# A change to a kernel

A Trainium2 kernel in raw Bass. Each change is traced through the code before it is run; then its result is given, and at the end why.

## The inputs

From the reference program:

~~~python
kernel_name = 'mk_recurrent_d2_jaxref_r8_7bb7ac'
~~~

The reference program's inputs, by name, type and shape:

~~~text
L0_attn_x: float32 [2, 1024, 128]
L0_attn_Wqkv: float32 [128, 384]
L0_attn_bqkv: float32 [384]
L0_attn_Wproj: float32 [128, 128]
L0_attn_bproj: float32 [128]
L0_ffn_norm_gamma: float32 [128]
L0_ffn_slot_norm_gamma: float32 [128]
L0_ffn_slot_embeds: float32 [8, 64, 128]
L0_ffn_w1: float32 [8, 128, 512]
L0_ffn_b1: float32 [8, 512]
L0_ffn_w2: float32 [8, 512, 128]
L0_ffn_b2: float32 [8, 128]
L1_attn_w_qkv: float32 [384, 128]
L1_attn_b_qkv: float32 [384]
L1_attn_w_out: float32 [128, 128]
L1_attn_b_out: float32 [128]
L1_ffn_wg: float32 [128, 16]
L1_ffn_bg: float32 [16]
L1_ffn_w1: float32 [16, 128, 32]
L1_ffn_b1: float32 [16, 32]
L1_ffn_w2: float32 [16, 32, 128]
L1_ffn_b2: float32 [16, 128]
L1_ffn_gamma: float32 [128]
L1_ffn_beta: float32 [128]
~~~

## The kernel

This version passes the check below. Parts that the changes do not touch are left out, as marked.

~~~python
from contextlib import ExitStack
import concourse.bass as bass
import numpy as np
# ... lines 4 to 9 stand in the diff
AX = mybir.AxisListType
P = 128
B, T, E = 2, 1024, 128
NT = B * T // P
TB = T // P
H, D = 16, 8
HG = 4
# ... lines 17 to 31 stand in the diff
LN_EPS = 1e-5
NE0, SL0, HID0 = 8, 64, 512
# ... lines 34 to 43 left out
UNITS, STEP = [], []
for half in range(2):
    first = 4 * half
# ... lines 47 to 50 left out
    STEP.append((len(UNITS), 4, half, [first], (0,)))
    UNITS += [[(first, h, q, 512, 0)] for h in range(HG)]
# ... lines 53 to 59 stand in the diff
HALF_END = [max(n for n in range(NS) if STEP[n][2] == half) for half in range(2)]
PATTERN = [[(i, 0, 512)] for i in (4, 5, 6, 7)] + [
# ... lines 62 to 64 left out
NM = 2 * len(PATTERN)
def place(step, head, j):
    first, count = STEP[step][0], STEP[step][1]
    for u in range(first, first + count):
        for piece in UNITS[u]:
            if piece[0] == j and piece[1] == head:
                return u, piece
# ... lines 72 to 78 stand in the diff
    "xT": (0.46, "A", (("ACT", 0.6),)), "v": (0.9, "A", (("ACT", 0.6),)), "qk": (0.88, "D", (("DVE", 2.25),)),
    "xrT": (0.46, "A", (("ACT", 0.6),)), "embT": (0.46, "A", (("ACT", 0.6),)),
# ... lines 81 to 87 left out
    "stat": (0, "", (("DVE", 2.8),)), "embstat": (0, "", (("DVE", 9.5),)),
    "emb": (0, "", (("POOL", 6.0),)),
# ... lines 90 to 100 stand in the diff
def cost(what):
    kind, arg = what[0], what[1:]
# ... lines 103 to 116 left out
def needs(what):
    kind, arg = what[0], what[1:]
    L, c = (arg + (0, 0))[:2]
# ... lines 120 to 124 left out
    if kind == "norm":
        return [("root", L, c)]
# ... lines 127 to 142 stand in the diff
        return [("norm", 0, L, 3)]
    if kind == "xrT":
# ... lines 145 to 204 left out
        return [("z", L, 3)]
    if kind == "lnroot":
# ... lines 207 to 235 stand in the diff
    if kind == "out":
        return [("pvout", n, u)] + ([("heads",) + divmod(n // GB - 1, 2)] if n >= GB else [])
# ... lines 238 to 249 left out
def streams():
    made = []
    for L in range(2):
# ... lines 253 to 259 stand in the diff
    made.append([("lt", u) for u in range(B * NB0)])
    made.append([("diag", u) for u in range(B * NB0)])
    made.append([w for u in range(B * NB0) for w in (("disp", u, 0), ("disp", u, 1), ("slot", u, 0), ("slot", u, 1))])
# ... lines 263 to 272 left out
        w for k in range(ROUNDS) for w in (("count", k), ("total", k))] + [("limit",), ("offs",)])
    made.append([("hid1", c, f) for c in range(4) for f in range(FC1)])
# ... lines 275 to 281 stand in the diff
    made.append([("mask", n, s) for n in groups for s in range(NS) if STEP[s][4]])
    made.append([("pv", n, s) for n in groups for s in range(NS)])
# ... lines 284 to 290 left out
def schedule():
    rows = streams()
    price, tail, users, follows = {}, {}, {}, {}
    for row in rows:
        for k, what in enumerate(row):
            price[what] = cost(what)
            follows[what] = row[k + 1] if k + 1 < len(row) else None
            for w in needs(what):
                users.setdefault(w, []).append(what)
# ... lines 300 to 305 stand in the diff
        if follows[what]:
            ends.append(max([pe] + [us for _, us in takers]) + tail[follows[what]])
        return max(ends, default=0.0)
    stack = list(price)
    while stack:
        what = stack[-1]
        left = [w for w in users.get(what, []) + [follows[what]] * bool(follows[what]) if w not in tail]
        if left:
            stack += left
# ... lines 315 to 321 stand in the diff
    waiting = [row[::-1] for row in rows]
    tiling, burst = None, None
    while any(waiting):
        ready = []
        for row in waiting:
            if not row or any(w not in done for w in needs(row[-1])):
                continue
            what = row[-1]
            kind = what[0]
# ... lines 331 to 342 stand in the diff
            placed = max(idle, key=lambda r: tail[r[1]])
# ... lines 344 to 350 stand in the diff
        kind = what[0]
        pe, ring, takers = price[what]
# ... lines 353 to 363 left out
        done[what] = end
        if kind in GELU:
# ... lines 366 to 368 left out
CELL, UNIT, NTH = {}, {}, {}
for what in ORDER:
    if cost(what)[1] == "A":
        CELL[what] = len(CELL)
    elif cost(what)[1] == "D":
        UNIT[what] = len(UNIT)
    NTH[what] = 1 + sum(w[0] == what[0] for w in NTH)
def summed(n, step):
    return n * NS + step + 1
def refine(eng, own, src, guess, work):
    for _ in range(3):
        own.link(eng.tensor_tensor(work, guess, guess, ALU.mult))
        own.link(eng.tensor_tensor(work, work, src, ALU.mult))
        own.link(eng.tensor_scalar(work, work, -0.5, 1.5, ALU.mult, ALU.add))
        own.link(eng.tensor_tensor(guess, guess, work, ALU.mult))
def normalise(eng, src, dst, mv, scale, tiles):
    for t in tiles:
        last = eng.tensor_scalar(dst[:, t, :], src[:, t, :], mv[:, t, 0:1], scale[:, t:t + 1], ALU.subtract, ALU.mult)
    return last
class Chain:
    def __init__(self, eng, sem):
        self.eng, self.sem, self.n = eng, sem, 0
    def link(self, ins):
        self.n += 1
        ins.then_inc(self.sem, 1)
        self.eng.wait_ge(self.sem, self.n)
def wait(eng, sem, value):
    if not isinstance(value, int) or value > 0:
        eng.wait_ge(sem, value)
def block_kernel(nc, a, out):
    ctx = ExitStack()
    with ctx:
        def sb(name, shape, dt=F32):
# ... lines 402 to 409 stand in the diff
        rot = sb("rot", [P, 2, T])
        gate = sb("gate", [P, NT, E])
        ident = sb("ident", [P, P])
        identb = sb("identb", [P, P], BF16)
        maskq = sb("maskq", [P, P], BF16)
        stat = sb("stat", [P, 7, 16])
        root = sb("root", [P, 2, 3, NT])
# ... lines 417 to 422 left out
        wv = sb("wv", [P, E])
        wp = sb("wp", [P, E])
# ... lines 425 to 438 stand in the diff
        attT = sb("attT", [P, 2, BANK])
        outT = sb("outT", [P, 2, BANK])
# ... lines 441 to 448 stand in the diff
        pick = sb("pick", [P, 4])
# ... lines 450 to 456 stand in the diff
        slotsT = F[:, 6144:7168].rearrange("p (b c) -> p b c", b=B)
        semb = F[:, 7168:7680].rearrange("p (k d) -> p k d", k=NB0)
        semT = F[:, 7680:8192]
# ... lines 460 to 473 left out
        before = F[:, 4480:4608]
# ... lines 475 to 486 left out
        ps = ctx.enter_context(nc.psum_tensor("ps", [P, 8, BANK], F32))
        def bank(n):
            return ps[:, n, :]
# ... lines 490 to 493 left out
        s_xin = [sem(f"x_in{c}") for c in range(4)]
        s_ident, s_masks, s_rot = sem("identity_in"), sem("masks_in"), sem("rotation_in")
        s_wA, s_wB, s_bv = sem("projection_weights"), sem("output_weights"), sem("value_bias")
        s_emb_in, s_f0 = sem("slots_in"), sem("soft_weights")
        s_we = [sem(f"expert_weights{s}") for s in range(4)]
        s_f1 = sem("routed_weights")
        s_pad, s_ones = sem("value_padding"), sem("key_ones")
        s_units_full = sem("units_full")
        s_units_read = [sem(f"units_read{s}") for s in range(2)]
# ... lines 503 to 514 stand in the diff
        s_logit, s_es, s_route, s_count = sem("logits"), sem("logit_exps"), sem("route"), sem("count")
        s_limit, s_taken, s_lnstat, s_ln = sem("limit"), sem("taken"), sem("z_moments"), sem("z_scaled")
        s_dve, s_pool = sem("vector_own"), sem("pool_own")
        s_out = sem("out_stored")
        block = ctx.enter_context(nc.Block())
        @block.sync
        def _(sp):
# ... lines 522 to 527 left out
            sp.dma_start(semb, a["slot_emb"]).then_inc(s_emb_in, 16)
            sp.dma_start(gam0[:, :, :], a["gam0"]).then_inc(s_f0, 16)
            sp.dma_start(b1c[:, :, :], a["b1_0"]).then_inc(s_f0, 16)
            sp.dma_start(b2b, a["b2_0"]).then_inc(s_f0, 16)
            for what in ORDER:
                kind, arg = what[0], what[1:]
                if kind == "store":
                    L, c = arg
                    b, half = divmod(c, 2)
# ... lines 537 to 575 stand in the diff
                        sp.wait_ge(s_cells_full, CELL["slot", B * NB0 - 1, 1] + 1)
                    else:
                        sp.wait_ge(s_units_full, UNIT["eo", (e - 4) // 2] + 1)
                    sp.dma_start(w1s[:, e % 4, :], a["w1_0"][:, e, :]).then_inc(s_we[e % 4], 16)
                    sp.dma_start(w2s[:, e % 4], a["w2_0"][:, e]).then_inc(s_we[e % 4], 16)
                elif kind == "ldwA":
                    last = UNIT["qk", 0, 3, 1]
                    sp.wait_ge(s_units_read[last % 2], last // 2 + 1)
# ... lines 584 to 590 left out
                elif kind == "ldf1":
                    sp.wait_ge(s_cells_read, CELL["mix", NT - 1] + 1)
                    for dst, name in ((wg, "wg"), (bgb, "bgb"), (rw1, "rw1"), (rw2, "rw2"), (rb1, "rb1"), (rb2, "rb2"),
                                      (gam1, "gam1"), (bet1, "bet1"), (blocksum, "blocksum"), (before, "before"),
                                      (rank, "rank"), (steps, "steps"), (spread, "spread")):
                        sp.dma_start(dst, a[name]).then_inc(s_f1, 16)
                elif kind == "res":
                    c, = arg
                    b, half = divmod(c, 2)
                    sp.wait_ge(s_added, NTH["add", 1, c])
                    sp.dma_start(out[b, half * BANK:half * BANK + BANK, :].rearrange("(i p) e -> p i e", p=P),
                                 x[:, 4 * c:4 * c + 4, :]).then_inc(s_out, 16)
            sp.wait_ge(s_out, 64)
        @block.gpsimd
# ... lines 605 to 636 stand in the diff
                elif kind == "emb":
                    pool.wait_ge(s_embstat, 1)
                    refine(pool, own, *(eroot[:, n, :] for n in range(3)))
                    for k in range(NB0):
                        last = pool.tensor_scalar(semb[:, k, :], semb[:, k, :], eroot[:, 1, k:k + 1], None, ALU.mult)
                    own.link(last)
                    pool.tensor_tensor(semb, semb, gam0[:, 1:2, :].to_broadcast([P, NB0, E]), ALU.mult).then_inc(s_emb, 1)
                elif kind == "xr":
# ... lines 645 to 647 left out
                    pool.wait_ge(s_norm, NTH["norm", 0, c, 3])
                    for t in range(4 * c, 4 * c + 4):
                        last = pool.tensor_scalar(xr[:, t, :], xn[:, t, :], root[:, 1, 1, t:t + 1], None, ALU.mult)
# ... lines 651 to 663 stand in the diff
                    slot = first % RING
                    pool.wait_ge(s_cells_read, CELL["exp", n, first + number - 1] + 1)
# ... lines 666 to 668 left out
                                                  channel_multiplier=-1)
                    last.then_inc(s_masked, 1)
# ... lines 671 to 680 stand in the diff
                    if L or b:
                        pool.wait_ge(s_cells_full, CELL[("attT",) + divmod(4 * L + 2 * b - 1, 4)] + 1)
                    pool.tensor_tensor(att[:, :, :, :], raw[:, :, :, :, 0:D].rearrange("p i g h c -> p (i g h) c"),
                                       rden[:, :, :, :].rearrange("p i g h -> p (i g h)").unsqueeze(2).to_broadcast(
                                           [P, TB * GB * HG, D]), ALU.mult).then_inc(s_heads, 1)
# ... lines 686 to 709 left out
        def _(act):
            for dst, name, done in ((ident, "ident", s_ident), (wqk, "wqk0", s_wA), (wv, "wv0", s_wA), (bqk, "bqk0", s_wA),
                                    (identb, "identb", s_masks), (maskq, "maskq", s_masks),
                                    (wp, "wp0", s_wB), (bpb, "bpb0", s_wB), (bv, "bv", s_bv)):
                act.dma_start(dst[:], a[name]).then_inc(done, 16)
            for what in ORDER:
                kind, arg = what[0], what[1:]
                at = 4 + CELL.get(what, 0) % 3
                pair = 2 * (UNIT.get(what, 0) % 2)
                if kind in ("xT", "xrT"):
                    c = arg[-1]
                    act.wait_ge(s_cells_full, CELL[what] + 1)
                    act.activation(xnT[:, BANK * c:BANK * c + BANK], bank(at), ACT.Copy).then_inc(s_cells_read, 1)
# ... lines 723 to 745 stand in the diff
                    act.activation(dispT[:, u % 2, :], two_banks(pair).rearrange("p n c -> p (n c)"), ACT.Exp,
                                   bias=stat[:, 2, u:u + 1], accum_out=stat[:, 3, u:u + 1]
                                   ).then_inc(s_units_read[pair // 2], 1)
                elif kind == "disp":
                    u, half = arg
                    act.wait_ge(s_cells_full, CELL[what] + 1)
                    act.activation(disp[:, u % 2, 4 * half:4 * half + 4, :].rearrange("p i c -> p (i c)"), bank(at), ACT.Copy
                                   ).then_inc(s_cells_read, 1)
                elif kind == "slot":
                    b, k = divmod(arg[0], NB0)
                    first = P * k + SL0 * arg[1]
# ... lines 757 to 800 left out
                elif kind == "hid1":
# ... lines 802 to 805 left out
                    act.activation(rhid[:, FC1 * (c % 2) + f, :], bank(at), ACT.Gelu, bias=rb1[:, f:f + 1]
                                   ).then_inc(s_cells_read, 1)
                elif kind == "exp":
                    n, u = arg
                    act.wait_ge(s_cells_full, CELL[what] + 1)
                    if n * NU + u >= RING:
                        act.wait_ge(s_pv, summed_steps(n * NU + u - RING))
                    act.activation(probs[:, u % RING, :], bank(at), ACT.Exp, scale=SCALE).then_inc(s_cells_read, 1)
                elif kind == "shift":
# ... lines 815 to 821 stand in the diff
                    n, half = arg
                    act.wait_ge(s_pv, summed(n, HALF_END[half]))
                    act.activation(outT[:, half, :], bank(7), ACT.Copy).then_inc(s_outT, 1)
                elif kind == "out":
                    n, half = arg
                    act.wait_ge(s_cells_full, CELL[what] + 1)
                    wait(act, s_heads, n // GB)
# ... lines 829 to 832 left out
        def _(dve):
# ... lines 834 to 844 left out
            def routes(part):
                logit, soft, low, pick1, pick2, tmp = sc
# ... lines 847 to 866 left out
                else:
# ... lines 868 to 873 left out
                    own.link(dve.tensor_scalar(both, both, float(B), None, ALU.mult))
# ... lines 875 to 880 stand in the diff
                unit = UNIT.get(what, 0)
                pair = 2 * (unit % 2)
                if kind == "stat":
                    L, c = arg
                    kinds, four = slice(0, 1 if L else 2), slice(4 * c, 4 * c + 4)
                    if L:
                        dve.wait_ge(s_added, NTH["add", 0, c])
# ... lines 888 to 896 left out
                elif kind == "root" and arg[0] == 0:
                    L, c = arg
                    four = slice(4 * c, 4 * c + 4)
                    dve.wait_ge(s_stat, NTH["stat", L, c])
                    refine(dve, own, *(root[:, :, n, four] for n in range(3)))
                elif kind == "norm" and arg[0] == 0:
                    L, c, k = arg
                    normalise(dve, x, xn, mv, root[:, 0, 1, :], range(4 * c + k, 4 * c + k + 1)).then_inc(s_norm, 1)
                elif kind == "qk":
                    L, c, n = arg
# ... lines 907 to 923 stand in the diff
                    own.link(dve.tensor_tensor(eroot[:, 0, :], emv[:, :, 0], emv[:, :, 0], ALU.mult))
                    own.link(dve.tensor_tensor(eroot[:, 0, :], eroot[:, 0, :], emv[:, :, 1], ALU.add))
                    own.link(dve.tensor_scalar(eroot[:, 0, :], eroot[:, 0, :], 1e-24 / E, None, ALU.max))
                    guess(eroot[:, 1, :], eroot[:, 0, :]).then_inc(s_embstat, 1)
                elif kind == "lt":
                    u, = arg
                    dve.wait_ge(s_units_full, unit + 1)
# ... lines 931 to 1035 left out
                elif kind == "max":
                    heads, pattern = 2 * (arg[1] % 2), arg[1] // 2
# ... lines 1038 to 1041 left out
                    dst = maxes[:, heads:heads + 2]
                    if pattern < 4:
                        src, dst = both, dst[:, :, 4 + pattern, 0]
                    elif pattern < 6:
                        i = 2 + 4 * (pattern - 4)
                        src, dst = both.rearrange("p h (n c) -> p h n c", n=2), dst[:, :, i:i + 2, 1]
                    else:
                        src = both.rearrange("p h (n c) -> p h n c", n=4)
                        dst = dst[:, :, 1:TB:2, 2] if pattern == 6 else dst[:, :, 4 * (pattern - 7):4 * (pattern - 7) + 4, 3]
# ... lines 1051 to 1060 left out
        def _(pe):
            def mm(out_, lhsT, rhs, first=True, last=True):
                return pe.matmul(out_, lhsT, rhs, start=first, stop=last)
            for what in ORDER:
                kind, arg = what[0], what[1:]
                cell, unit = CELL.get(what, 0), UNIT.get(what, 0)
                at, pair = 4 + cell % 3, 2 * (unit % 2)
# ... lines 1068 to 1130 left out
                elif kind == "eo":
                    k, = arg
                    pe.wait_ge(s_cells_read, CELL["hid", 2 * k + 1] + 1)
                    for b in range(B):
                        for c in range(HC0):
                            for e in (2 * k, 2 * k + 1):
                                low = SL0 * (e % 2)
# ... lines 1138 to 1200 left out
                elif kind == "hid1":
# ... lines 1202 to 1207 left out
                    last.then_inc(s_cells_full, 1)
                elif kind == "z":
                    c, k = arg
                    pe.wait_ge(s_cells_read, CELL["hid1", c, FC1 - 1] + 1)
                    b, i = divmod(4 * c + k, TB)
                    for f in range(FC1):
                        mm(quarter(pair, 0), rhid[:, FC1 * (c % 2) + f, P * k:P * k + P], rw2[:, f, :], f == 0, False)
                    q, half = divmod(i, 2)
# ... lines 1216 to 1223 stand in the diff
                            mm(bank(pair + k).rearrange("p (n c) -> p n c", n=4), identb[:, :],
# ... lines 1225 to 1254 stand in the diff
                    if diagonal:
                        pe.wait_ge(s_masked, NTH["mask", n, step])
# ... lines 1257 to 1263 stand in the diff
                    n, half = arg
                    pe.wait_ge(s_outT, 2 * n + half + 1)
                    for i in range(4):
                        last = pe.transpose(quarter(at, i), outT[:, half, P * i:P * i + P], ident[:, :])
                    last.then_inc(s_cells_full, 1)
# ... lines 1269 to 1298 left out
    for L in range(2):
# ... lines 1300 to 1345 left out
~~~

## The check

Each version is built for the chip and then run in the instruction-level simulator with its race detector on. The run must end, and the outputs must be finite and agree with the reference within bounds. A version can fail by a data race, a semaphore race, a deadlock, NaN or inf, wrong values, a read of memory that it has not written, or a refusal by the build. The simulator fills memory that was never written with NaN and refuses most reads of bytes that still belong to an earlier tile. The race detector takes semaphore waits and drains, with what follows from them, as order. Queue order serves between TensorE's matmuls and transposes, except in the row-tile case below; on another engine it does not order a compute instruction's write after an earlier compute instruction's read, whatever the distance. It also counts as data races, when nothing orders them, two engines on one PSUM bank and 32-partition quadrant, reads included; two matmuls from different row tiles of one tiling mode into one bank and quadrant; and two Pool instructions in which different Q7 cores both read or both write the same 16 partitions, the cores being counted from each operand's start partition. A wait on an engine's compute instruction covers its earlier compute instructions. Most reads of SBUF or PSUM bytes last written under another tensor's name are refused, padding included.

## Change 1, to the kernel above

~~~diff
--- before.py
+++ after.py
@@ -4,6 +4,7 @@
 from concourse import mybir
 F32 = mybir.dt.float32
 BF16 = mybir.dt.bfloat16
+F32R = mybir.dt.float32r
 I32 = mybir.dt.int32
 ALU = mybir.AluOpType
 ACT = mybir.ActivationFunctionType
@@ -17,15 +18,16 @@
 GB = H // HG
 NG = B * GB
 SCALE = float(D) ** -0.5
-TERMS = 9
-KR = TERMS * D
-KM = KR + 2
-MR = 4 * D
+KR = 4 * D
+KM = KR + 3
+TILE = 64
+HALF_MASK = -(1 << 12)
 VC = D + 1
 VP = 32
-QUERY_COPIES = ((0, 0, 2), (2, 0, 3))
-KEY_COPIES = ((0, 0, 3), (3, 0, 2), (5, 1, 1), (6, 0, 1))
+QUERY_COPIES = (slice(0, 4, 2), slice(1, 4, 2))
+KEY_COPIES = (slice(0, 2), slice(2, 4))
 STORES = 16 * (len(QUERY_COPIES) + len(KEY_COPIES))
+LOADED = 3
 NEG = -1.0e30
 FLOOR = -3.0e38
 BANK = 512
@@ -53,7 +55,7 @@
     STEP.append((len(UNITS), 4, half, [first + 1, first + 3], (0, 384)))
     UNITS += [[(first + 1, h, q + 128, 384, 0), (first + 3, h, q + 384, 128, 384)] for h in range(HG)]
     STEP.append((len(UNITS), 2, half, [first + 2], (0, 256)))
-    UNITS += [[(first + 2, h, q + 256, 256, 0), (first + 2, h + 1, q + 256, 256, 256)] for h in (0, 2)]
+    UNITS += [[(first + 2, h, q + 256, 256, 0), (first + 2, h + 2, q + 256, 256, 256)] for h in range(2)]
 NU = len(UNITS)
 RING = NU // 3
 NS = len(STEP)
@@ -72,7 +74,7 @@
 def summed_steps(unit):
     n, u = divmod(unit, NU)
     return n * NS + next(k for k in range(NS) if u < STEP[k][0] + STEP[k][1]) + 1
-HOP, TILING, COLUMN, COLUMN4, LAND, SLACK = 0.2, 0.1, 0.000425, 0.0017, 4.0, 0.0
+HOP, TILING, COLUMN, COLUMN4, LAND, FIRST = 0.2, 0.1, 0.000425, 0.0017, 4.0, 3.0
 ENGINES = ("PE", "ACT", "DVE", "POOL", "SP")
 GELU = ("hid", "hid1")
 COST = {
@@ -90,11 +92,11 @@
     "diag": (0, "", (("DVE", 0.2), ("POOL", 2.0))), "rs": (0, "", (("DVE", 0.2),)), "heads": (0, "", (("DVE", 1.0), ("POOL", 2.0))),
     "routes": (0, "", (("DVE", 2.3),)), "count": (0, "", (("DVE", 1.7),)), "limit": (0, "", (("DVE", 2.2),)),
     "lnstat": (0, "", (("DVE", 2.8),)), "lnroot": (0, "", (("POOL", 2.4),)), "ln": (0, "", (("POOL", 1.6),)), "top": (0, "", (("DVE", 0.3), ("POOL", 0.5))),
-    "high": (0, "", (("ACT", 0.63),)), "middle": (0, "", (("ACT", 0.63),)), "silu": (0, "", (("ACT", 3.7),)),
+    "high": (0, "", (("DVE", 0.5),)), "silu": (0, "", (("ACT", 3.7),)),
     "es": (0, "", (("ACT", 0.4),)), "pvout": (0, "", (("ACT", 0.6),)),
-    "sum": (0, "", (("POOL", 1.27),)), "left": (0, "", (("POOL", 1.16),)), "low": (0, "", (("POOL", 1.16),)),
-    "xr": (0, "", (("POOL", 3.7),)), "vg": (0, "", (("POOL", 0.46),)), "add": (0, "", (("POOL", 2.6),)),
-    "store": (0, "", (("SP", 4.0),)), "ldmax": (0, "", (("SP", 1.3),)), "ldexp": (0, "", (("SP", 4.0),)),
+    "sum": (0, "", (("POOL", 1.27),)), "low": (0, "", (("POOL", 1.16),)),
+    "xr": (0, "", (("POOL", 3.7),)), "add": (0, "", (("POOL", 2.6),)),
+    "store": (0, "", (("SP", 2.4),)), "ld": (0, "", (("SP", 2.4),)),
     "ldw": (0, "", (("SP", 1.3),)), "ldwA": (0, "", (("SP", 2.0),)), "ldwB": (0, "", (("SP", 2.0),)),
     "ldf1": (0, "", (("SP", 8.0),)), "res": (0, "", (("SP", 0.7),)),
 }
@@ -127,16 +129,17 @@
     if kind == "xT":
         return [("norm", L, c, 3)]
     if kind == "v":
-        return [("xT", L, c)] + ([("vg", 4 * (c // 2) + 3), ("ldwA",)] if L else [])
+        return [("xT", L, c)] + ([("pv", GB * (c // 2) + GB - 1, NS - 1), ("ldwA",)] if L else [])
     if kind == "qk":
-        before = (L, c - 1) if c else (L - 1, 3)
-        return [("v", L, c)] + ([("low",) + before + (arg[2],)] if before[0] >= 0 else [])
+        before = c - 2 if c >= 2 else c + 2
+        made = [("store", L if c >= 2 else L - 1, before)] if L or c >= 2 else []
+        return [("v", L, c)] + made + ([("sum", L, c - 1, arg[2])] if c else [("sum", L - 1, 3, arg[2])] if L else [])
     if kind == "sum":
         return [("qk",) + arg]
     if kind == "high":
-        return [("sum",) + arg] + ([("store", L, c - 2)] if c >= 2 else [("store", 0, c + 2)] if L else [])
-    if kind in ("left", "middle", "low"):
-        return [({"left": "high", "middle": "left", "low": "middle"}[kind],) + arg]
+        return [("sum",) + arg]
+    if kind == "low":
+        return [("high",) + arg]
     if kind == "store":
         return [("low", L, c, 0), ("low", L, c, 1)]
     if kind == "xr":
@@ -207,29 +210,25 @@
         return [("lnstat", L)]
     if kind == "ln":
         return [("lnroot", L)]
-    if kind == "ldmax":
+    if kind == "ld":
         return [("store", n // NG, 2 * (n // GB % 2) + 1), ("store", n // NG, 2 * (n // GB % 2))] + (
-            [("max", n - 2, NM - 1)] if n >= 2 else [])
-    if kind == "ldexp":
-        return [("ldmax", n)] + ([("exp", n - 2, NU - 1)] if n >= 2 else [])
-    if kind == "vg":
-        return [("v", n // NG, 2 * (n // GB % 2) + k) for k in range(2)] + ([("pv", n - 2, NS - 1)] if n >= 2 else [])
+            [("max", n - LOADED, NM - 1), ("exp", n - LOADED, NU - 1)] if n >= LOADED else [])
     if kind == "max":
-        return [("ldmax", n)]
+        return [("ld", n)]
     if kind == "top":
-        return [("max", n, NM - 1)] + ([("shift", n - 1)] if n else [])
+        return [("max", n, NM - 1)] + ([("shift", n - 2)] if n >= 2 else [])
     if kind == "shift":
-        return [("top", n)] + ([("exp", n - 2, NU - 1)] if n >= 2 else []) + ([("exp", n - 1, 0)] if n else [])
+        return [("top", n)] + ([("exp", n - 1, 0)] if n else [])
     if kind == "exp":
         unit = n * NU + u - RING
-        return ([("shift", n), ("ldexp", n)] if u == 0 else []) + (
+        return ([("shift", n)] if u == 0 else []) + (
             [("pv",) + divmod(summed_steps(unit) - 1, NS)] if unit >= 0 else [])
     if kind == "mask":
         return [("exp", n, STEP[u][0] + STEP[u][1] - 1)]
     if kind == "pv":
         start = u in (0, HALF_END[0] + 1)
         return [("mask", n, u) if STEP[u][4] else ("exp", n, STEP[u][0] + STEP[u][1] - 1)] + (
-            [("vg", n)] if u == 0 else []) + (
+            [("v", n // NG, 2 * (n // GB % 2) + k) for k in range(2)] if u == 0 else []) + (
             [("pvout", n, 0) if u else ("pvout", n - 1, 1)] if start and (n or u) else [])
     if kind == "pvout":
         return [("pv", n, HALF_END[u])] + ([("out", n - 1, u)] if n else [])
@@ -253,7 +252,7 @@
         for c in range(4):
             made.append([("stat", L, c), ("root", L, c)] + [("norm", L, c, k) for k in range(4)] + [
                 ("xT", L, c), ("v", L, c), ("qk", L, c, 0), ("qk", L, c, 1)])
-            made += [[(kind, L, c, n) for kind in ("sum", "high", "left", "middle", "low")] for n in range(2)]
+            made += [[(kind, L, c, n) for kind in ("sum", "high", "low")] for n in range(2)]
         made.append([("store", L, c) for c in range(4)])
     made += [[("xr", c), ("xrT", c)] for c in range(4)]
     made.append([("embstat",), ("emb",), ("embT",)])
@@ -275,7 +274,7 @@
     made.append([("z", c, k) for c in range(4) for k in range(4)])
     made += [[("lnstat", c), ("lnroot", c)] + [("ln", c, k) for k in range(4)] for c in range(4)]
     groups = range(2 * NG)
-    made += [[("ldmax", n) for n in groups], [("ldexp", n) for n in groups], [("vg", n) for n in groups]]
+    made += [[("ld", n) for n in groups]]
     made.append([w for n in groups for w in [("max", n, u) for u in range(NM)] + [("top", n)]])
     made.append([("shift", n) for n in groups])
     made.append([("exp", n, u) for n in groups for u in range(NU)])
@@ -300,6 +299,8 @@
     def lasts(what):
         pe, ring, takers = price[what]
         return pe + sum(us + HOP for _, us in takers) + (LAND if takers and takers[0][0] == "SP" or what[0] == "shift" else 0.0)
+    def first(what):
+        return "PE" if price[what][0] else price[what][2][0][0]
     def behind(what):
         pe, ring, takers = price[what]
         ends = [lasts(what) + tail[w] for w in users.get(what, ())]
@@ -315,7 +316,7 @@
         else:
             tail[what] = behind(what)
             stack.pop()
-    order, done = [], {}
+    order, done, last = [], {}, {what: takers[-1][0] if takers else "PE" for what, (_, _, takers) in price.items()}
     clock = dict.fromkeys(ENGINES, 0.0)
     size = {"A": 3, "D": 2}
     rings = {"A": [0.0] * 3, "D": [0.0] * 2}
@@ -331,12 +332,14 @@
             if burst and kind != burst and (kind == "exp" or kind in GELU or kind in ("silu", "es", "lt", "lg")):
                 continue
             pe, ring, takers = price[what]
-            at = max([done[w] + HOP for w in needs(what)], default=0.0)
+            at = max([done[w] + (HOP if pe or takers[0][0] != last[w] else 0.0) for w in needs(what)], default=0.0)
+            if kind == "stat" and not what[1]:
+                at = FIRST + what[2]
             if ring:
                 at = max(at, rings[ring][-size[ring]] + HOP)
             ready.append((at, what, row))
         now = [r for r in ready if r[0] <= clock["PE"]]
-        idle = [r for r in now if not price[r[1]][0] and clock[price[r[1]][2][0][0]] <= clock["PE"] + SLACK]
+        idle = [r for r in now if not price[r[1]][0] and clock[price[r[1]][2][0][0]] <= clock["PE"]]
         turn = max(now, key=lambda r: tail[r[1]], default=None)
         fed = [r for r in now if price[r[1]][0]]
         if idle:
@@ -344,7 +347,7 @@
         elif turn:
             placed = turn if not fed or not price[turn[1]][0] else max(fed, key=lambda r: tail[r[1]])
         else:
-            placed = min(ready, key=lambda r: (r[0], -tail[r[1]]))
+            placed = min(ready, key=lambda r: (max(r[0], clock[first(r[1])]), -tail[r[1]]))
         at, what, row = placed
         row.pop()
         order.append(what)
@@ -402,8 +405,8 @@
             return ctx.enter_context(nc.sbuf_tensor(name, shape, dt))
         def sem(name):
             return ctx.enter_context(nc.semaphore(name))
-        q_dram = [nc.dram_tensor(f"q_thirds{n}", [B, 5, D, H, T], BF16, kind="Internal").ap() for n in range(2)]
-        k_dram = [nc.dram_tensor(f"k_thirds{n}", [B, 7, D, H, T], BF16, kind="Internal").ap() for n in range(2)]
+        q_dram = [nc.dram_tensor(f"q_halves{n}", [B, 4, D, H, T], F32, kind="Internal").ap() for n in range(2)]
+        k_dram = [nc.dram_tensor(f"k_halves{n}", [B, 4, D, H, T], F32, kind="Internal").ap() for n in range(2)]
         x = sb("x", [P, NT, E])
         xn = sb("xn", [P, NT, E])
         xnT = sb("xnT", [P, NT * P])
@@ -425,14 +428,11 @@
         bqk = sb("bqk", [P, 2])
         bv = sb("bv", [P, 2])
         bpb = sb("bpb", [P, E])
-        rope = sb("rope", [P, 2, 2, BANK])
-        third = sb("third", [P, 2, 2, 3, BANK], BF16)
-        qmx = sb("qmx", [P, 2, T], BF16)
-        kmx = sb("kmx", [P, 2, T], BF16)
-        qop = sb("qop", [P, 2, HG, T], BF16)
-        kop = sb("kop", [P, 2, HG, T], BF16)
+        rope = sb("rope", [P, 2, BANK])
+        halves = sb("halves", [P, 2, 2, 2, BANK])
+        qop = sb("qop", [P, LOADED, 2, T])
+        kop = sb("kop", [P, LOADED, 2, T])
         vals = sb("vals", [P, B, TB, H, VC])
-        vgrp = sb("vgrp", [P, 2, TB, HG, VP])
         probs = sb("probs", [P, RING, BANK])
         raw = sb("raw", [P, TB, GB, HG, VC])
         att = sb("att", [P, TB, GB * HG, D])
@@ -441,8 +441,8 @@
         rden = sb("rden", [P, TB, GB, HG])
         maxes = sb("maxes", [P, HG, TB, 4])
         top = sb("top", [P, 2, HG, TB])
-        shift = sb("shift", [P, 2, HG, TB], BF16)
-        shiftT = sb("shiftT", [2 * HG * TB, P], BF16)
+        shift = sb("shift", [P, 2, 2, 2, 2, TB], BF16)
+        shiftT = sb("shiftT", [2 * HG * TB, P])
         gam0 = sb("gam0", [P, 2, E])
         b1c = sb("b1c", [P, NE0, HC0])
         count = sb("count", [P, 3])
@@ -450,7 +450,7 @@
         chosen = sb("chosen", [P, 1], I32)
         tried = sb("tried", [P, 3], I32)
         need = sb("need", [P, 1])
-        F = sb("F", [P, 9984])
+        F = sb("F", [P, 9728])
         xr = F[:, 0:2048].rearrange("p (t e) -> p t e", t=NT)
         dispT = F[:, 2048:4096].rearrange("p (r t) -> p r t", r=2)
         disp = F[:, 4096:6144].rearrange("p (r i c) -> p r i c", r=2, i=TB)
@@ -503,12 +503,11 @@
         s_cells_full, s_cells_read = sem("cells_full"), sem("cells_read")
         s_stat, s_norm, s_xr = sem("row_moments"), sem("normed"), sem("soft_xr")
         s_embstat, s_emb = sem("slot_moments"), sem("soft_emb")
-        s_summed, s_high, s_left, s_middle, s_low = (sem(w) for w in ("summed", "high", "less_high", "middle", "low"))
+        s_summed, s_high, s_low = sem("summed"), sem("high"), sem("low")
         s_stored = [sem(f"stored{r}") for r in range(2)]
-        s_mload = [sem(f"max_operands{r}") for r in range(2)]
-        s_xload = [sem(f"exp_operands{r}") for r in range(2)]
-        s_shift_in = [sem(f"shift_in{r}") for r in range(2)]
-        s_vgrp, s_rowtop, s_top, s_masked, s_pv = sem("group_values"), sem("row_tops"), sem("shift_ready"), sem("diagonal_masked"), sem("values_summed")
+        s_load = [sem(f"operands{r}") for r in range(LOADED)]
+        s_shift_in = [sem(f"shift_in{r}") for r in range(LOADED)]
+        s_clear, s_rowtop, s_top, s_masked, s_pv = sem("sums_cleared"), sem("row_tops"), sem("shift_ready"), sem("diagonal_masked"), sem("values_summed")
         s_outT, s_rden, s_heads, s_added = sem("sums_copied"), sem("denominators"), sem("heads_normalised"), sem("x_added")
         s_colmax, s_colsum, s_diag, s_rowmax, s_rsum = sem("column_max"), sem("column_sum"), sem("column_scaled"), sem("row_max"), sem("row_scale")
         s_silu = sem("gate_ready")
@@ -537,39 +536,30 @@
                     span = slice(half * BANK, half * BANK + BANK)
                     for n, dram, copies in ((0, q_dram[L], QUERY_COPIES), (1, k_dram[L], KEY_COPIES)):
                         sp.wait_ge(s_low, NTH["low", L, c, n])
-                        for a0, first, number in copies:
-                            sp.dma_start(dram[b, a0:a0 + number, :, :, span].rearrange("a d h t -> (d h) a t"),
-                                         third[:, half, n, first:first + number, :]).then_inc(s_stored[half], 16)
-                elif kind == "ldmax":
+                        for places in copies:
+                            sp.dma_start(dram[b, places, :, :, span].rearrange("a d h t -> (d h) a t"),
+                                         halves[:, half, n, :, :]).then_inc(s_stored[half], 16)
+                elif kind == "ld":
                     n, = arg
-                    L, b, heads = n // NG, n // GB % 2, slice(n % GB * HG, n % GB * HG + HG)
+                    r, L, b = n % LOADED, n // NG, n // GB % 2
                     for half in range(2):
                         sp.wait_ge(s_stored[half], STORES * (2 * L + b + 1))
-                    if n >= 2:
-                        sp.wait_ge(s_units_full, UNIT["max", n - 2, NM - 1] + 1)
-                    for dst, dram, a0 in ((qmx, q_dram[L], 0), (kmx, k_dram[L], 3)):
-                        sp.dma_start(dst[:, n % 2, :], dram[b, a0:a0 + 4, :, heads, :].rearrange("a d h t -> h (a d) t")
-                                     ).then_inc(s_mload[n % 2], 16)
-                elif kind == "ldexp":
-                    n, = arg
-                    r, L, b, heads = n % 2, n // NG, n // GB % 2, slice(n % GB * HG, n % GB * HG + HG)
-                    if n >= 2:
-                        sp.wait_ge(s_cells_full, CELL["exp", n - 2, NU - 1] + 1)
+                    if n >= LOADED:
+                        sp.wait_ge(s_units_full, UNIT["max", n - LOADED, NM - 1] + 1)
+                        sp.wait_ge(s_cells_full, CELL["exp", n - LOADED, NU - 1] + 1)
                     else:
-                        sp.wait_ge(s_ones, 2)
-                    q_rows = q_dram[L][b, 2:5, :, heads, :].rearrange("a d h t -> (a d) (h t)")
-                    k_rows = k_dram[L][b, 0:5, :, heads, :].rearrange("a d h t -> (a d) (h t)")
-                    for i in range(3):
-                        rows_i = slice(3 * D * i, 3 * D * i + 3 * D)
-                        sp.dma_start(qop[rows_i, r, :, :].rearrange("p h t -> p (h t)"), q_rows).then_inc(s_xload[r], 16)
-                        sp.dma_start(kop[rows_i, r, :, :].rearrange("p h t -> p (h t)"),
-                                     k_rows[D * i:D * i + 3 * D, :]).then_inc(s_xload[r], 16)
+                        sp.wait_ge(s_ones, 4 * LOADED)
+                    for dst, dram in ((qop, q_dram[L]), (kop, k_dram[L])):
+                        for t in range(2):
+                            heads = slice(n % GB * HG + t, n % GB * HG + HG, 2)
+                            sp.dma_start(dst[TILE * t:TILE * t + KR, r, :, :],
+                                         dram[b, :, :, heads, :].rearrange("a d h t -> (a d) h t")).then_inc(s_load[r], 16)
                 elif kind == "shift":
                     n, = arg
                     sp.wait_ge(s_cells_read, CELL[what] + 1)
-                    for part in range(2):
-                        sp.dma_start(qop[KR + part:KR + part + 1, n % 2, :, :],
-                                     shiftT[HG * TB * part:HG * TB * part + HG * TB, :]).then_inc(s_shift_in[n % 2], 16)
+                    for t in range(2):
+                        sp.dma_start(qop[TILE * t + KR + 1:TILE * t + KM, n % LOADED, :, :],
+                                     shiftT[HG * TB * t:HG * TB * t + HG * TB, :]).then_inc(s_shift_in[n % LOADED], 16)
                 elif kind == "ldw":
                     e, = arg
                     if e < 4:
@@ -605,32 +595,20 @@
         def _(pool):
             own = Chain(pool, s_pool)
             pool.memset(vals[:, :, :, :, :], 1.0).then_inc(s_pad, 1)
-            for r in range(2):
-                pool.memset(vgrp[:, r], 0.0).then_inc(s_pad, 1)
-            pool.wait_ge(s_pad, 3)
+            pool.wait_ge(s_pad, 1)
             for what in ORDER:
                 kind, arg = what[0], what[1:]
                 if kind == "sum":
                     L, c, n = arg
                     unit = UNIT["qk", L, c, n]
                     pool.wait_ge(s_units_read[unit % 2], unit // 2 + 1)
-                    pool.tensor_tensor(rope[:, 0, n, :], rope[:, 0, n, :], rope[:, 1, n, :], ALU.add).then_inc(s_summed, 1)
-                elif kind == "left":
-                    L, c, n = arg
-                    pool.wait_ge(s_summed, NTH["sum", L, c, n])
-                    pool.wait_ge(s_high, NTH["high", L, c, n])
-                    pool.tensor_tensor(rope[:, 0, n, :], rope[:, 0, n, :], third[:, c % 2, n, 0, :],
-                                       ALU.subtract).then_inc(s_left, 1)
+                    whole = halves[:, c % 2, n, 1, :]
+                    pool.tensor_tensor(whole, whole, rope[:, n, :], ALU.add).then_inc(s_summed, 1)
                 elif kind == "low":
                     L, c, n = arg
-                    pool.wait_ge(s_left, NTH["left", L, c, n])
-                    pool.wait_ge(s_middle, NTH["middle", L, c, n])
-                    pool.tensor_tensor(third[:, c % 2, n, 2, :], rope[:, 0, n, :], third[:, c % 2, n, 1, :],
-                                       ALU.subtract).then_inc(s_low, 1)
-                elif kind == "root" and arg[0]:
-                    L, c = arg
-                    pool.wait_ge(s_stat, NTH["stat", L, c])
-                    refine(pool, own, *(root[:, 0, n, 4 * c:4 * c + 4] for n in range(3)))
+                    pool.wait_ge(s_high, NTH["high", L, c, n])
+                    whole = halves[:, c % 2, n, 1, :]
+                    pool.tensor_tensor(whole, whole, halves[:, c % 2, n, 0, :], ALU.subtract).then_inc(s_low, 1)
                 elif kind == "norm" and arg[0]:
                     L, c, k = arg
                     normalise(pool, x, xn, mv, root[:, 0, 1, :], range(4 * c + k, 4 * c + k + 1)).then_inc(s_norm, 1)
@@ -651,13 +629,6 @@
                     own.link(last)
                     pool.tensor_tensor(xr[:, four, :], xr[:, four, :], gam0[:, 0:1, :].to_broadcast([P, 4, E]),
                                        ALU.mult).then_inc(s_xr, 1)
-                elif kind == "vg":
-                    n, = arg
-                    b, heads = n // GB % 2, slice(n % GB * HG, n % GB * HG + HG)
-                    pool.wait_ge(s_cells_read, CELL["v", n // NG, 2 * b + 1] + 1)
-                    if n >= 2:
-                        pool.wait_ge(s_pv, summed(n - 2, NS - 1))
-                    pool.tensor_copy(vgrp[:, n % 2, :, :, 0:VC], vals[:, b, :, heads, :]).then_inc(s_vgrp, 1)
                 elif kind == "mask":
                     n, step = arg
                     first, number = STEP[step][0], STEP[step][1]
@@ -671,10 +642,13 @@
                 elif kind == "top":
                     n, = arg
                     pool.wait_ge(s_rowtop, n + 1)
-                    if n:
-                        pool.wait_ge(s_cells_full, CELL["shift", n - 1] + 1)
-                    own.link(pool.tensor_copy(shift[:, 0], top[:, n % 2]))
-                    pool.tensor_tensor(shift[:, 1], top[:, n % 2], shift[:, 0], ALU.subtract).then_inc(s_top, 1)
+                    if n >= 2:
+                        pool.wait_ge(s_cells_full, CELL["shift", n - 2] + 1)
+                    for t in range(2):
+                        high, heads = shift[:, n % 2, t, 0], top[:, n % 2, t:HG:2, :]
+                        own.link(pool.tensor_copy(high, heads))
+                        last = pool.tensor_tensor(shift[:, n % 2, t, 1], heads, high, ALU.subtract)
+                    last.then_inc(s_top, 1)
                 elif kind == "heads":
                     L, b = arg
                     pool.wait_ge(s_rden, NTH["heads", L, b])
@@ -723,23 +697,14 @@
                 elif kind == "v":
                     L, c = arg
                     act.wait_ge(s_cells_full, CELL[what] + 1)
-                    act.wait_ge(s_pad, 3)
+                    act.wait_ge(s_pad, 1)
                     if L:
-                        act.wait_ge(s_vgrp, GB * (c // 2) + GB)
+                        act.wait_ge(s_pv, summed(GB * (c // 2) + GB - 1, NS - 1))
                     act.activation(vals[:, c // 2, 4 * (c % 2):4 * (c % 2) + 4, :, 0:D].rearrange("p k h c -> p (k h) c"),
                                    bank(at).rearrange("p (n c) -> p n c", c=D), ACT.Copy).then_inc(s_cells_read, 1)
                 elif kind == "embT":
                     act.wait_ge(s_cells_full, CELL[what] + 1)
                     act.activation(semT, bank(at), ACT.Copy).then_inc(s_cells_read, 1)
-                elif kind == "high":
-                    L, c, n = arg
-                    act.wait_ge(s_summed, NTH["sum", L, c, n])
-                    wait(act, s_stored[c % 2], STORES * (2 * L + c // 2))
-                    act.activation(third[:, c % 2, n, 0, :], rope[:, 0, n, :], ACT.Copy).then_inc(s_high, 1)
-                elif kind == "middle":
-                    L, c, n = arg
-                    act.wait_ge(s_left, NTH["left", L, c, n])
-                    act.activation(third[:, c % 2, n, 1, :], rope[:, 0, n, :], ACT.Copy).then_inc(s_middle, 1)
                 elif kind == "lt":
                     u, = arg
                     act.wait_ge(s_colmax, NTH[what])
@@ -815,7 +780,7 @@
                     n, = arg
                     act.wait_ge(s_cells_full, CELL[what] + 1)
                     if n:
-                        act.wait_ge(s_shift_in[(n - 1) % 2], 32 * ((n - 1) // 2 + 1))
+                        act.wait_ge(s_shift_in[(n - 1) % LOADED], 32 * ((n - 1) // LOADED + 1))
                     act.activation(shiftT[:, :], bank(at)[0:2 * HG * TB, 0:P // 2].bitcast(BF16), ACT.Copy
                                    ).then_inc(s_cells_read, 1)
                 elif kind == "pvout":
@@ -875,6 +840,7 @@
                     for b in range(B):
                         last = dve.tensor_tensor(route[:, :, b, :], masked[:, b], both, ALU.mult)
                     last.then_inc(s_route, 1)
+            dve.memset(bank(7), 0.0).then_inc(s_clear, 1)
             own.link(dve.memset(maxes[:, :, :, :], FLOOR))
             for what in ORDER:
                 kind, arg = what[0], what[1:]
@@ -907,17 +873,25 @@
                     dve.wait_ge(s_units_full, unit + 1)
                     dve.wait_ge(s_rot, 16)
                     if L or c:
-                        dve.wait_ge(s_low, NTH[("low", L, c - 1, n) if c else ("low", 0, 3, n)])
+                        dve.wait_ge(s_summed, NTH[("sum", L, c - 1, n) if c else ("sum", 0, 3, n)])
+                    wait(dve, s_stored[c % 2], STORES * (2 * L + c // 2))
                     half = P // 2
                     span = slice(BANK * (c % 2), BANK * (c % 2) + BANK)
-                    dve.scalar_tensor_tensor(rope[:, 0, n, :], bank(pair), bqk[:, n:n + 1], rot[:, 0, span], ALU.add, ALU.mult)
+                    dve.scalar_tensor_tensor(halves[:, c % 2, n, 1, :], bank(pair), bqk[:, n:n + 1], rot[:, 0, span], ALU.add, ALU.mult)
                     for src, dst in ((slice(half, P), slice(0, half)), (slice(0, half), slice(half, P))):
-                        last = dve.scalar_tensor_tensor(rope[dst, 1, n, :], ps[src, pair, :], bqk[src, n:n + 1],
+                        last = dve.scalar_tensor_tensor(rope[dst, n, :], ps[src, pair, :], bqk[src, n:n + 1],
                                                         rot[src, 1, span], ALU.add, ALU.mult)
                     last.then_inc(s_units_read[pair // 2], 1)
+                elif kind == "high":
+                    L, c, n = arg
+                    dve.wait_ge(s_summed, NTH["sum", L, c, n])
+                    dve.tensor_scalar(halves[:, c % 2, n, 0, :].bitcast(I32), halves[:, c % 2, n, 1, :].bitcast(I32), HALF_MASK, None,
+                                      ALU.bitwise_and).then_inc(s_high, 1)
                 elif kind == "embstat":
-                    for r in range(2):
-                        dve.memset(kop[64:KM, r], 1.0).then_inc(s_ones, 1)
+                    for r in range(LOADED):
+                        for t in range(2):
+                            dve.memset(qop[TILE * t + KR:TILE * t + KM, r, :, :], 0.0).then_inc(s_ones, 1)
+                            dve.memset(kop[TILE * t + KR:TILE * t + KM, r, :, :], 1.0).then_inc(s_ones, 1)
                     dve.wait_ge(s_emb_in, 16)
                     dve.wait_ge(s_f0, 48)
                     moments(semb, ebn, emv, range(NB0))
@@ -1216,8 +1190,8 @@
                     mm(quarter(pair, 0), taken[:, P * half:P * half + P], rb2[:, q, b, :], False, True).then_inc(s_units_full, 1)
                 elif kind == "max":
                     n, u = arg
-                    r, heads, pieces, diagonal = n % 2, (2 * (u % 2), 2 * (u % 2) + 1), PATTERN[u // 2], u // 2 >= 7
-                    pe.wait_ge(s_mload[r], 32 * (n // 2 + 1))
+                    r, pieces, diagonal = n % LOADED, PATTERN[u // 2], u // 2 >= 7
+                    pe.wait_ge(s_load[r], 64 * (n // LOADED + 1))
                     pe.wait_ge(s_masks, 32)
                     if diagonal:
                         for k in range(2):
@@ -1225,30 +1199,34 @@
                                maskq[:, :].unsqueeze(1).to_broadcast([P, 4, P]), True, False)
                     c = 0
                     for i, k0, w in pieces:
-                        for k, h in enumerate(heads):
-                            rows_h = slice(MR * h, MR * h + MR)
-                            last = mm(bank(pair + k)[:, c:c + w], qmx[rows_h, r, P * i:P * i + P],
-                                      kmx[rows_h, r, k0:k0 + w], not diagonal, not diagonal or c + w == BANK)
+                        for t in range(2):
+                            rows_t = slice(TILE * t, TILE * t + KR + 1)
+                            last = mm(bank(pair + t)[:, c:c + w], qop[rows_t, r, u % 2, P * i:P * i + P].bitcast(F32R),
+                                      kop[rows_t, r, u % 2, k0:k0 + w].bitcast(F32R), not diagonal,
+                                      not diagonal or c + w == BANK)
                         c += w
                     last.then_inc(s_units_full, 1)
                 elif kind == "exp":
                     n, u = arg
-                    r = n % 2
+                    r = n % LOADED
                     if u == 0:
-                        pe.wait_ge(s_xload[r], 96 * (n // 2 + 1))
-                        pe.wait_ge(s_shift_in[r], 32 * (n // 2 + 1))
+                        pe.wait_ge(s_load[r], 64 * (n // LOADED + 1))
+                        pe.wait_ge(s_shift_in[r], 32 * (n // LOADED + 1))
                     for j, h, q, w, c in UNITS[u]:
-                        last = mm(bank(at)[:, c:c + w], kop[0:KM, r, h, P * j:P * j + P], qop[0:KM, r, h, q:q + w])
+                        rows_h = slice(TILE * (h % 2), TILE * (h % 2) + KM)
+                        last = mm(bank(at)[:, c:c + w], kop[rows_h, r, h // 2, P * j:P * j + P].bitcast(F32R),
+                                  qop[rows_h, r, h // 2, q:q + w].bitcast(F32R))
                     last.then_inc(s_cells_full, 1)
                 elif kind == "shift":
                     pe.wait_ge(s_top, arg[0] + 1)
                     pe.transpose(bank(at)[0:2 * HG * TB, 0:P // 2].bitcast(BF16),
-                                 shift[:, :, :, :].rearrange("p a h i -> p (a h i)"), identb[:, :]).then_inc(s_cells_full, 1)
+                                 shift[:, arg[0] % 2].rearrange("p t a h i -> p (t a h i)"), identb[:, :]).then_inc(s_cells_full, 1)
                 elif kind == "pv":
                     n, step = arg
                     first, number, half, keys, diagonal = STEP[step]
                     if step == 0:
-                        pe.wait_ge(s_vgrp, n + 1)
+                        pe.wait_ge(s_clear, 1)
+                        pe.wait_ge(s_cells_read, CELL["v", n // NG, 2 * (n // GB % 2) + 1] + 1)
                     if step in (0, HALF_END[0] + 1):
                         wait(pe, s_outT, 2 * n + half)
                     pe.wait_ge(s_cells_read, CELL["exp", n, first + number - 1] + 1)
@@ -1257,7 +1235,7 @@
                     for j in keys:
                         for h in range(HG):
                             u, (_, _, q, w, c) = place(step, h, j)
-                            last = mm(ps[VP * h:VP * h + VP, 7, q % BANK:q % BANK + w], vgrp[:, n % 2, j, h, :],
+                            last = mm(ps[VP * h:VP * h + VC, 7, q % BANK:q % BANK + w], vals[:, n // GB % 2, j, n % GB * HG + h, :],
                                       probs[:, u % RING, c:c + w], j == 0, step == HALF_END[half] and j == keys[-1])
                     last.then_inc(s_pv, 1)
                 elif kind == "out":
~~~

### Trace

1. The hunks, in order.
- Constants: `F32R`, `KR = 32`, `KM = 35`, `TILE = 64`, four copies for `STORES`, `LOADED = 3`. The half-step units now pair `h` with `h + 2`.
- Scheduler: `HOP`, `FIRST`, prices and needs; `left`, `middle`, `vg`, `ldmax` and `ldexp` leave, and `ld` enters.
- Storage: float32 `q_halves`/`k_halves`, smaller `rope`, `halves`, `qop`/`kop` with three slots, no `vgrp`, larger `shift`, float32 `shiftT`, `F` of 9728.
- Semaphores: `s_load`, three of `s_shift_in`, `s_clear`.
- SP: the store, `ld` and `shift` transfers.
- Pool: one memset, `sum`, `low`, and the blocks `left`, `root and arg[0]` and `vg` removed; `top` double-buffered.
- ScalarE: `v` waits on `s_pv`; `high` and `middle` removed; the shift wait is modulo 3.
- VectorE: memset of bank 7, `qk` into `halves`, `high` as a bit mask, and twelve memsets for `s_ones`.
- TensorE: `max`, `exp`, `shift` and `pv` operands.

2. Does SBUF still fit? Per partition, `rope` goes from 8192 to 4096 bytes, and `third` at 12288 becomes `halves` at 16384. `qmx` and `kmx` free 8192. `qop` and `kop` go from 32768 to 49152, `vgrp` frees 8192, and `F` shrinks by 1024. `shift` grows by 128 bytes and `shiftT` by 128. The net is -768 bytes, so space is not at issue. The slices of `F` in the omitted lines cannot be checked against 9728.

3. Do the stores and loads count correctly? `STORES = 16 * 4 = 64`. Each chunk issues two DMAs for q and two for k, all on `s_stored[half]`, giving 64. For L=0, b=0, `ld` waits for 64 on both halves; for L=1, b=1, it waits for 256. Each load issues 2 × 2 DMAs, 64 on `s_load[r]`. Group 0 waits for 64, group 3 for 128 on slot 0, and group 7 (slot 1) for 192. The counts agree.

4. Who writes operand rows 32 to 34 and 96 to 98? VectorE memsets `qop` to 0 and `kop` to 1, for 3 slots × 2 tiles × 2 tensors = 12 increments. The first loads wait for `4 * LOADED = 12`. The shift DMAs later overwrite q rows 33 and 34, and 97 and 98, only. `max` uses 33 rows and therefore reads q row 32, which is zero, and k row 32, which is one. The rows are written and harmless.

5. Does the shift layout match? `shift[:, n % 2]` flattens as t, part, head, i: 64 columns of bf16. Each t gives 32 rows × 128 = 4096 values, and the destination is 2 partitions × 2 × 1024 = 4096. The slot wait is 32 × (n // 3 + 1), two DMAs of 16 each. `shiftT` is rewritten only after the previous shift load, by `s_shift_in[(n - 1) % LOADED]`. This holds.

6. Is the rotary chain ordered? For L=0, c=0, VectorE writes `halves[..., 1, :]` and `rope`. Pool waits on `s_units_read`, adds in place and increments `s_summed`; VectorE `high` waits for that. Pool `low` waits on `s_high` before subtracting. For c=2, `qk` waits on `s_stored[0]` at 64 before reusing `halves`, and on `s_summed` before reusing `rope`. Both reuses are covered.

7. Can row tiles collide in PSUM? In `max`, t=0 writes `bank(pair)` and t=1 writes `bank(pair + 1)`. In `exp`, the two pieces of a cell are now one head, or heads 0 and 2, or 1 and 3, so `h % 2` is equal and one row tile writes each bank. In `pv`, four column tiles write nine partitions each with full K. `bank(7)` is cleared before the first `pv`, through `s_clear`, so ScalarE's whole-bank copy finds numbers in the unused partitions.

8. Is reuse of `vals` protected with `vgrp` gone? For L=1, c=0, ScalarE waits on `s_pv` for `summed(1, NS - 1)`, so groups 0 and 1 of batch 0 are finished. TensorE waits for the second `v` cell of its batch before the first step. This closes.

9. What did the removed Pool block `root and arg[0]` carry? It held `pool.wait_ge(s_stat, NTH["stat", L, c])` and `refine(pool, own, *(root[:, 0, n, 4 * c:4 * c + 4] ...))`. Is the work taken over elsewhere? VectorE's printed handler is still `elif kind == "root" and arg[0] == 0:`, and the diff adds no handler for layer 1. `streams` still places `("root", L, c)` for both layers, but neither engine acts on it for L=1.

10. Does anything else order Pool's layer-1 `norm`? Take L=1, c=0, k=0. Pool runs `normalise(pool, x, xn, mv, root[:, 0, 1, :], range(0, 1)).then_inc(s_norm, 1)`, and the block begins directly, with no wait. It reads `mv[:, 0, 0:1]` and `root[:, 0, 1, 0:1]`. VectorE's `stat` for (1, 0) waits on `s_added` and produces the moments and first guess, signalling `s_stat`, as the deleted refine and VectorE's own root handler show. With the deleted wait gone, Pool can pass from its own `add` for (0, 0) straight to the normalisation.

11. Could an earlier Pool wait cover that `stat`? `ORDER` is a list made at build time and supplies no runtime order between engines. Pool waits such as `s_rowtop` might cover it by accident for some chunks. The 16 layer-1 norms come in four chunks, each needing its own `stat`, and a layer-1 `s_rowtop` needs projections made from those norms. Part of `add` is omitted, but it precedes the `stat` it feeds. The Trainium skill's overview states that the engines run in parallel and synchronise only through semaphores. VectorE's writes to `mv` and `root` are thus unordered with Pool's reads.

12. What follows in values? Even with lucky timing, layer 1 would be scaled by an unrefined guess of the inverse root, since the three Newton passes are gone. That would be a numeric error, met only after the race.

13. Weighing: loads, shift layout, operand rows and PSUM tiles close. The missing `s_stat` wait before the layer-1 norms leaves a cross-engine read after write in SBUF without order, and the detector should report it ahead of any comparison of outputs. The missing refinement ranks second. The forecast is a data race on `mv` or `root` at the start of layer 1.

Verdict before the run: it fails with a data race (chance of passing: 5 in 100).

### Result

The version failed with a data race.

~~~text
RaceCondition: Single-core race (core 0)
READ(x) without proper synchronization with prior op WRITE(x) which is Pool instruction #141, but this READ is only synchronized with Pool instructions through #140.
Prior Instruction I-580 :  PL TensorTensor wait:S[pool_own]>=31 out=[dt.float32@x_set+512:[[2048, 128], [1, 512]]] in=[dt.float32@x_set+512:[[2048, 128], [1, 512]], dt.float32@gate_set+512:[[2048, 128], [1, 512]]] op=AluOpType.add  update:S[x_added]++1
Current Instruction I-590 :  PL TensorScalarPtr out=[dt.float32@xn_set+512:[[2048, 128], [1, 128]]] in=[dt.float32@x_set+512:[[2048, 128], [1, 128]], dt.float32@mv_set+8:[[32, 128], [1, 1]], dt.float32@root_set+20:[[96, 128], [1, 1]]] op0=AluOpType.subtract reverse0=False op1=AluOpType.mult reverse1=False apply_transpose=False is_tensor_scalar_addr=False is_scalar_tensor_tensor=False is_tensor_tensor_scan=False negate_second_output=False  update:S[normed]++1
~~~

## Trying a fix

Steps 9 and 10 found this. Offsets `x_set+512`, `mv_set+8` and `root_set+20` all name t = 4, layer-1 chunk 1: I-590 is `norm` after the `add` of I-580. The deleted `s_stat` wait also ordered Pool's own `x` write; its refine is missing too. No other printed place loses one.

~~~diff
--- before.py
+++ after.py
@@ -610,4 +610,8 @@
                     whole = halves[:, c % 2, n, 1, :]
                     pool.tensor_tensor(whole, whole, halves[:, c % 2, n, 0, :], ALU.subtract).then_inc(s_low, 1)
+                elif kind == "root" and arg[0]:
+                    L, c = arg
+                    pool.wait_ge(s_stat, NTH["stat", L, c])
+                    refine(pool, own, *(root[:, 0, n, 4 * c:4 * c + 4] for n in range(3)))
                 elif kind == "norm" and arg[0]:
                     L, c, k = arg
~~~

VectorE's `stat` waits on `s_added`, so the restored wait orders both Pool's `add` and VectorE's moments before the refine and the norms. `needs` already places `root` after `stat` and before `norm`, so no cycle is added, and `own` counts its links itself. No space changes. What remains is a second fault behind the first: left-out slices of the shorter `F`, or the float32r operands. The printed counts of loads, shifts and stores close, so a pass is likely. Chance of passing: 91 in 100.

The patched version passed the check.

The pass confirms that the restored block removes the race and keeps every output within bounds; the patched version was not run on a chip. It cures the fault and gives up no part of the change. The wait and the Newton passes came back in one block, so neither is proven alone. The forecast says "`needs` already places `root` after `stat`", but that entry is left out; the printed row in `streams` does so.

## Why change 1 failed

Issue order on Pool is not a wait: that rule comes from the message and the check. Before the change one wait on `s_stat` protected the layer-1 `norm` in two ways. VectorE's layer-1 `stat` first waits on `s_added`, so the wait covered Pool's own `add`, and it covered VectorE's results in `mv` and `root`. The deleted `refine` gave the `x` pair a second cover: each `own.link` waits on `s_pool`, and a wait on a Pool instruction covers the earlier ones, the `add` included. It did not order VectorE's `stat`; only the `s_stat` wait did.

On a chip the `x` pair alone is doubtful: both operands start at partition 0, and the Trainium skill's GPSIMD page warns of partitions that a different core wrote. The same deletion leaves VectorE's results unordered with Pool, on engines that run in parallel, and drops the refinement, so a chip would be harmed (not run).

The trace in hindsight. Steps 9 and 10 decided it: the deleted block took the `s_stat` wait along. Step 13 names the wrong pair: it forecasts "a data race on `mv` or `root`", and the report is of Pool's add against Pool's read of `x`, in chunk 1. Step 10 came near with "its own `add` for (0, 0)", but did not treat `x` as the racing buffer.

Step 2 is false: "`shiftT` by 128" should be 256 (128 × 2 bytes to 128 × 4), so "-768 bytes" should be -640.

Step 8 is false in its numbers: `GB = H // HG` is 4, so for L=1, c=0 ScalarE waits for `summed(3, NS - 1)`, which covers groups 0 to 3 of batch 0, not "groups 0 and 1". The conclusion about `vals` stands.

Step 11 guesses at accidental cover by other Pool waits; the result settles that none covered the reported norm of chunk 1. The missing refinement of step 12 was never run to a comparison, and the patched version restores it. The size of `F` rested on left-out lines; the pass of the patched version settles it for the simulator.

To carry over. When a change deletes a handler that both waits and computes, list every access its wait ordered through the other engine's own waits, including the same engine's earlier writes, and look for who now does its arithmetic.
